# A change to a kernel

A Trainium2 kernel in raw Bass. Each change is traced through the code before it is run; then its result is given, and at the end why.

## The inputs

From the reference program:

~~~python
kernel_name = 'mk_decoder_postln_d1_seqx_r8_6d6fa4'
~~~

The reference program's inputs, by name, type and shape:

~~~text
x: float32 [32, 128, 128]
ctx_1024: float32 [32, 128, 128]
L0_attn_qkv_w: float32 [384, 128]
L0_attn_qkv_b: float32 [384]
L0_attn_out_w: float32 [128, 128]
L0_attn_out_b: float32 [128]
L0_xattn_W_proj: float32 [128, 128]
L0_xattn_b_proj: float32 [128]
L0_ffn_wg: float32 [128, 8]
L0_ffn_W1: float32 [8, 128, 512]
L0_ffn_b1: float32 [8, 512]
L0_ffn_W2: float32 [8, 512, 128]
L0_ffn_b2: float32 [8, 128]
~~~

## The kernel

This version passes the check below. Parts that the changes do not touch are left out, as marked.

~~~python
import math
from contextlib import ExitStack
import concourse.bass as bass
from concourse import mybir
F32 = mybir.dt.float32
BF16 = mybir.dt.bfloat16
U32 = mybir.dt.uint32
ALU = mybir.AluOpType
ACT = mybir.ActivationFunctionType
AX_X = mybir.AxisListType.X
P = 128
FEATURE_EPS = 1e-6
# ... lines 13 to 21 left out
        self.eng, self.sem, self.n = eng, sem, 0
# ... lines 23 to 31 left out
def decoder(nc, x, ctx_in, qkv_w, qkv_b, out_w, out_b, proj_w, proj_b, wg, W1, b1, W2, b2, out):
    B, T, D = x.shape
    E, _, F = W1.shape
    HD = 8
    H = D // HD
    VW = 32
    SLOT = 16
    G = P // VW
    NA = H // G
    N = B * T
    CAP = int(N / E * 1.25) + 1
    ET = CAP // P
    JT = ET + 1
    ROWS = ET * P + 1
    HALVES = [(0, 321), (321, ROWS)]
# ... lines 47 to 59 stand in the diff
    ctx = ExitStack()
    with ctx:
        def sb(name, shape, dt=F32):
            return ctx.enter_context(nc.sbuf_tensor(name, shape, dt))
        def ring(name, n, shape, dt=F32):
            return [sb(f"{name}{k}", shape, dt) for k in range(n)]
        def sem(name):
            return ctx.enter_context(nc.semaphore(name))
        banks = ctx.enter_context(nc.psum_tensor("banks", [P, 8, 512], F32))
        BANKS = {name: used for name, _, used in JOBS}
        def bank(name):
# ... lines 71 to 73 left out
        def pair(name, half):
            lo, hi = BANKS[name][2 * half:2 * half + 2]
            return banks[:, lo:hi + 1:hi - lo, :]
        ident = sb("ident", [P, P])
# ... lines 78 to 83 left out
        zeros = sb("zeros", [P, TRASH * DR // P // 10])
# ... lines 85 to 88 left out
        ones = sb("ones", [P, H])
# ... lines 90 to 104 left out
        b2b = sb("b2b", [P, E, D])
# ... lines 106 to 122 left out
        r1 = sb("r1", [P, D])
# ... lines 124 to 144 left out
        x2 = ring("x2", 4, [P, DR])
# ... lines 146 to 156 left out
        carry = ring("carry", 2, [P, E])
        rc = sb("rc", [P, E])
        rcoh = sb("rcoh", [P, E])
        rank = sb("rank", [P, 1])
        slot0 = sb("slot0", [P, 1])
        slot1 = sb("slot1", [P, 1])
        over = sb("over", [P, 1])
        valid = sb("valid", [P, 1])
        rsum = sb("rsum", [P, 1])
        sidx = ring("sidx", 4, [P, 1], U32)
        w1_sb = ring("w1_sb", 2, [P, F])
# ... lines 168 to 173 stand in the diff
            assert at + 2 * size <= 4 * SC
            parts = [arena[:, at + k * size:at + (k + 1) * size] for k in range(2)]
            if len(shape) == 2:
                parts = [part.rearrange("p (a b) -> p a b", a=shape[0]) for part in parts]
            return parts, at + 2 * size
# ... lines 179 to 184 stand in the diff
        y_bank = max_bank + act_bank
        GROUPS = [(e, tiles) for e in range(E) for tiles in ([[0, 1], [2, 3, 4]] if e < E - 1 else [[0], [1, 2], [3, 4]])]
        r3 = ring("r3", 2, [P, ET, D])
        ot = ring("ot", 4, [P, 3, D])
        unfilled = sb("unfilled", [P, ET])
        idx = ring("idx", 3, [P, ET], U32)
        st3 = sb("st3", [P, 2, 6])
        mv3 = ring("mv3", 2, [P, ET, 2])
        ve3 = ring("ve3", 2, [P, ET])
        rs3 = ring("rs3", 2, [P, ET])
        restT = sb("restT", [P, E])
# ... lines 196 to 202 left out
        gate_in, b2_in, v_bias_in = sem("gate_in"), sem("b2_in"), sem("v_bias_in")
# ... lines 204 to 230 left out
        pv2_full, yx2_done, t2_full, y2_ready = sem("pv2_full"), sem("yx2_done"), sem("t2_full"), sem("y2_ready")
        y2T_full, y2T_done, o2_full, r2_ready = sem("y2T_full"), sem("y2T_done"), sem("o2_full"), sem("r2_ready")
        var2_ready, rstd2_ready, x2_ready = sem("var2_ready"), sem("rstd2_ready"), sem("x2_ready")
        fbs_ready, fb_ready = sem("fbs_ready"), sem("fb_ready")
        fb_out = [sem(f"fb_out{k}") for k in range(2)]
        x2T_full, x2T_done, lg_full, lg_out = sem("x2T_full"), sem("x2T_done"), sem("lg_full"), sem("lg_out")
        logits_ready, esum_ready, oh_ready = sem("logits_ready"), sem("esum_ready"), sem("oh_ready")
        rk_full, rk_out, slot_ready = sem("rk_full"), sem("rk_out"), sem("slot_ready")
        den1_ready, rec1_ready, rec2_ready, mxh_ready = sem("den1_ready"), sem("rec1_ready"), sem("rec2_ready"), sem("mxh_ready")
        st1_ready, mv1_ready, st2_ready, mv2_ready = sem("st1_ready"), sem("mv1_ready"), sem("st2_ready"), sem("mv2_ready")
        lmax_ready, cand_ready, top_ready = sem("lmax_ready"), sem("cand_ready"), sem("top_ready")
        rank_ready, valid_ready = sem("rank_ready"), sem("valid_ready")
        scattered = [sem(f"scattered{k}") for k in range(4)]
        dve_own, pool_own = sem("dve_own"), sem("pool_own")
# ... lines 245 to 250 stand in the diff
        rstd3_ready, ot_ready = sem("rstd3_ready"), sem("ot_ready")
        out_done = [sem(f"out_done{k}") for k in range(4)]
        er_in, rest_full, var_rest, rstd_rest = sem("er_in"), sem("rest_full"), sem("var_rest"), sem("rstd_rest")
        ot_rest, rest_out = sem("ot_rest"), sem("rest_out")
        COPIED = {"xT": [xT_done], "qkv": [v_done], "s1": [s1_out[0]] * 2 + [s1_out[1]] * 2, "pv1": [yx1_done],
                  "t1": [y1_ready], "y1T": [y1T_done], "o1": [r1_ready], "x1T": [x1T_done], "cT": [CE_ready],
                  "s2": [mx_out[0]] * 2 + [mx_out[1]] * 2, "mxT": [mxT_done],
                  "s2t": [p_out[0]] * 2 + [p_out[1]] * 2, "pv2": [yx2_done], "t2": [y2_ready], "y2T": [y2T_done],
                  "o2": [r2_ready], "x2T": [x2T_done], "lg": [lg_out], "rk": [rk_out]}
        CONSTS = 13
        block = ctx.enter_context(nc.Block())
        def at(op, b):
            if 0 <= b < B:
                op(b)
# ... lines 265 to 267 left out
        def _(sp):
            def load(b):
                k = b % RX
                wait(sp, xT_full, b - RX + 1)
                wait(sp, xb_ready, b - RX + 1)
                wait(sp, cT_full, b - RX + 1)
                wait(sp, v2_ready, b - RX + 1)
                sp.dma_start(X[k][:], x[b]).then_inc(x_in[k], 16)
                sp.dma_start(C[k][:], ctx_in[b]).then_inc(x_in[k], 16)
            def fallback(b):
                sp.wait_ge(fb_ready, b + 1)
                sp.dma_start(out[b], fb[b % 2][:]).then_inc(fb_out[b % 2], 16)
            def clear_rows():
                sp.wait_ge(zeros_ready, 1)
                view = buf.rearrange("n d -> (n d)").rearrange("(p f) -> p f", p=P)
                part = TRASH * DR // P // 10
                for k in range(10):
                    sp.dma_start(view[:, k * part:(k + 1) * part], zeros[:]).then_inc(zeros_out, 16)
            sp.dma_start(w_rows[:, 0:3, :], qkv_w.rearrange("(k p) d -> p k d", p=P)).then_inc(qkv_in, 16)
            sp.dma_start(qk_rows[:], qkv_b[0:2 * D].rearrange("(k p) -> k p", p=P)).then_inc(qkv_in, 16)
            load(0)
            sp.dma_start(v_bias[:], qkv_b[2 * D:3 * D].unsqueeze(0).broadcast_to([P, D])).then_inc(v_bias_in, 16)
            load(1)
            sp.dma_start(w_rows[:, 3, :], out_w).then_inc(weights_in, 16)
            sp.dma_start(w_rows[:, 4, :], proj_w).then_inc(weights_in, 16)
            sp.dma_start(b1_rows[:], b1.rearrange("e (k p) -> (e k) p", p=P)).then_inc(weights_in, 16)
            sp.dma_start(outb[:], out_b.unsqueeze(0).broadcast_to([P, D])).then_inc(biases_in, 16)
            sp.dma_start(projb[:], proj_b.unsqueeze(0).broadcast_to([P, D])).then_inc(biases_in, 16)
# ... lines 296 to 322 stand in the diff
                    expert_weights(e + 2)
                if e + 3 < E:
                    sp.wait_ge(y_done, (e + 1) * JT)
                    sp.wait_ge(idx_ready, e + 1)
                    expert_rows(e + 3)
            for k in range(4):
                sp.wait_ge(out_done[k], 16 * sum(len(GROUPS[n][1]) for n in range(k, len(GROUPS), 4)))
            sp.wait_ge(rest_out, 16)
        @block.gpsimd
        def _(pool):
            g = nc.gpsimd
            own = Seq(pool, pool_own)
            diag = dict(pattern=[[-1, P]], channel_multiplier=1, base=0)
            g.memset(ident[:], 0.0).then_inc(consts, 1)
            pool.wait_ge(consts, 1)
            g.affine_select(out=ident[:], in_=ident[:], compare_op=ALU.not_equal, fill=1.0, **diag).then_inc(ident_ready, 1)
            g.memset(minus_half[:], -0.5).then_inc(consts, 1)
            g.memset(identb[:], 0.0).then_inc(consts, 1)
            for mask in (later, earlier):
                g.memset(mask[:], 0.0).then_inc(consts, 1)
            pool.wait_ge(consts, 5)
            g.affine_select(out=identb[:], in_=identb[:], compare_op=ALU.not_equal, fill=1.0, **diag).then_inc(consts, 1)
            g.affine_select(out=later[:], in_=later[:], compare_op=ALU.is_ge, fill=MASKED, base=0,
                            pattern=[[0, NA], [1, P]], channel_multiplier=-1).then_inc(consts, 1)
            g.affine_select(out=earlier[:], in_=earlier[:], compare_op=ALU.is_ge, fill=MASKED, base=0,
                            pattern=[[0, NA], [-1, P]], channel_multiplier=1).then_inc(consts, 1)
            for k in range(4):
# ... lines 350 to 355 stand in the diff
            g.affine_select(out=upto_t[:], in_=upto_t[:], compare_op=ALU.is_ge, fill=0.0, base=0,
                            pattern=[[1, P]], channel_multiplier=-1).then_inc(consts, 1)
            for e in range(E):
                last = g.memset(rank_w[:, e:e + 1], float(E - e))
            last.then_inc(consts, 1)
            pool.wait_ge(consts, CONSTS)
            pool.wait_ge(V2_cleared, 2)
            def op_xb(b):
                landed(pool, b)
                if b == 0:
# ... lines 366 to 368 left out
            def op_v2(b):
                landed(pool, b)
                wait(pool, pv2_full, b - 3)
                g.tensor_copy(by_parity(V2[b % 4]),
                              C[b % RX][:].rearrange("p (s q d) -> p s q d", q=2, d=HD)).then_inc(v2_ready, 1)
            def op_QE(b):
                pool.wait_ge(q_done, b + 1)
                wait(pool, s1_full, b - 1)
                g.tensor_tensor(QE[b % 2][:], qT[b % 2][:].unsqueeze(1).broadcast_to([P, NA, P]),
                                head_mask[:].unsqueeze(2).broadcast_to([P, NA, P]), ALU.mult).then_inc(QE_ready, 1)
# ... lines 379 to 382 left out
            def op_x1(b):
# ... lines 384 to 386 left out
                g.tensor_scalar(x1[b % 4][:], r1[:], mv1[:, 0:1], rs1[:], ALU.subtract, ALU.mult).then_inc(x1_ready, 1)
# ... lines 388 to 394 left out
                wait(pool, fbs_ready, b)
                g.tensor_tensor(rs2[:], ve2[:], minus_half[:, 0:2], ALU.pow).then_inc(rstd2_ready, 1)
            def op_x2(b):
                pool.wait_ge(rstd2_ready, b + 1)
                wait(pool, x2T_full, b - 3)
                wait(pool, fb_ready, b - 3)
                wait(pool, scattered[b % 4], 16 * (b // 4))
                g.tensor_scalar(x2[b % 4][:, 0:D], r2[:], mv2[:, 0:1], rs2[:, 0:1], ALU.subtract, ALU.mult).then_inc(x2_ready, 1)
            def op_scatter(b):
                pool.wait_ge(x2_ready, b + 1)
# ... lines 405 to 410 stand in the diff
            for n in range(DRAIN):
                at(op_x1b, n - 3)
                at(op_v2, n)
                at(op_xb, n - 1)
                at(op_pow1, n - 2)
                at(op_x1, n - 2)
                at(op_pow2, n - 6)
                at(op_x2, n - 6)
                at(op_QE, n)
                at(op_scatter, n - 8)
# ... lines 421 to 466 left out
            def root(n):
                e, tiles = GROUPS[n]
                c0, c1 = tiles[0], tiles[-1] + 1
                pool.wait_ge(var3_ready, n + 1)
                if e >= 2:
                    pool.wait_ge(ot_ready, (e - 1) * ET)
                g.tensor_tensor(rs3[e % 2][:, c0:c1], ve3[e % 2][:, c0:c1], minus_half[:, 0:c1 - c0],
                                ALU.pow).then_inc(rstd3_ready, 1)
            def scatter(n, which):
                e, tiles = GROUPS[n]
                pool.wait_ge(idx_ready, e + 1)
                for t in which:
                    c = tiles[t]
                    pool.wait_ge(ot_ready, e * ET + c + 1)
# ... lines 481 to 512 left out
        def _(pe):
            pe.wait_ge(ident_ready, 1)
            def busy(count):
                for _ in range(count):
                    pe.matmul(banks[:, 7, 0:P], ident[:], ident[:], start=True, stop=True)
            busy(6)
            pe.wait_ge(qkv_in, 32)
            for k in range(3):
                pe.transpose(banks[:, 2, k * P:(k + 1) * P], w_rows[:, k, :], ident[:])
            pe.transpose(banks[:, 2, 3 * P:3 * P + 2], qk_rows[:], ident[0:2, 0:2]).then_inc(setup_full, 1)
            def turn_other_weights():
                pe.wait_ge(weights_in, 48)
                for k in range(2):
                    pe.transpose(banks[:, 1, k * P:(k + 1) * P], w_rows[:, 3 + k, :], ident[:])
                pe.transpose(banks[:, 1, 2 * P:2 * P + E * FC], b1_rows[:], ident[0:E * FC, 0:E * FC]).then_inc(wo_full, 1)
            last_on = {}
            def claim(name, b):
                for used, copied in zip(BANKS[name], COPIED[name]):
                    if used in last_on:
                        pe.wait_ge(*last_on[used])
                    last_on[used] = (copied, b + 1)
            def turned(name, src, rows=P):
                return pe.transpose(bank(name)[0:rows, 0:P], src, ident[:])
            def by_head(name, weights, moved, first=True):
                for a in range(NA):
                    for j, used in enumerate(BANKS[name]):
                        part = slice(VW * j, VW * (j + 1))
                        pe.matmul(banks[:, used, a * P:(a + 1) * P], weights(part, a), moved(part, a),
                                  start=first and a == 0, stop=False, tile_position=(VW * j, 0))
            def by_slot(name, weights, moved):
                for j, used in enumerate(BANKS[name]):
                    part = slice(VW * j, VW * (j + 1))
                    pe.matmul(banks[:, used, :], weights[part, :], moved[part, :, :].rearrange("p a t -> p (a t)"),
                              start=True, stop=False, tile_position=(VW * j, 0))
            lo, hi = slice(0, W2C), slice(W2C, P)
            def masked(used, rows, cols, at_rows, mask):
                view = banks[rows, used, :].rearrange("p (a t) -> p a t", a=NA)
                return pe.matmul(view[:, :, cols], identb[at_rows, at_rows], mask, start=False, stop=True,
                                 tile_position=(at_rows.start, rows.start))
            def causal_masks(half):
                b0, b1 = BANKS["s1"][2 * half:2 * half + 2]
# ... lines 554 to 557 left out
            def window_masks(name, half):
                b0, b1 = BANKS[name][2 * half:2 * half + 2]
# ... lines 560 to 584 left out
            def values(name, b, scored, V, ready):
                for half in range(2):
                    pe.wait_ge(ready[half], b + 1)
                    for q in range(2):
                        for s in range(G):
                            h = 2 * (G * half + s) + q
                            mm = pe.matmul(bank(name)[VW * s:VW * (s + 1), half * P:(half + 1) * P], V[:, h, :],
                                           scored[:, h // NA, h % NA, :], start=q == 0, stop=q == 1,
                                           tile_position=(0, VW * s))
                return mm
# ... lines 595 to 598 left out
            def by_token(name, src):
                for j in range(2):
                    mm = pe.transpose(bank(name)[:, j * P:(j + 1) * P], src[:, j, :], ident[:])
                return mm
# ... lines 603 to 641 left out
            def op_pv2(b):
                claim("pv2", b)
                pe.wait_ge(v2_ready, b + 1)
                values("pv2", b, P2[b % 2], V2[b % 4], p_out).then_inc(pv2_full, 1)
# ... lines 646 to 657 left out
            def op_x2T(b):
                claim("x2T", b)
                pe.wait_ge(x2_ready, b + 1)
                turned("x2T", x2[b % 4][:, 0:D]).then_inc(x2T_full, 1)
# ... lines 662 to 672 left out
            for n in range(DRAIN):
# ... lines 674 to 691 left out
                at(op_s2t, n - 3)
                at(op_rk, n - 8)
                if n == 2:
                    busy(5)
                at(op_x1T, n - 2)
                at(op_pv1, n - 1)
                at(op_s2, n - 2)
                at(op_y2T, n - 5)
                if n == 1:
                    busy(2)
                at(op_t1, n - 1)
# ... lines 703 to 708 stand in the diff
            op_o2(B - 8)
            op_o1(B - 4)
            op_qkv(B - 2)
            op_cT(B - 4)
            op_t2(B - 6)
            op_mxT(B - 5)
            op_s2t(B - 5)
            op_rk(B - 10)
            op_x1T(B - 4)
            op_pv1(B - 3)
            op_s2(B - 4)
# ... lines 720 to 784 left out
            op_s2t(B - 1)
            op_lg(B - 4)
            op_rk(B - 5)
            op_o2(B - 2)
            op_pv2(B - 1)
            op_rk(B - 4)
            op_x2T(B - 3)
            op_t2(B - 1)
            op_y2T(B - 1)
            op_lg(B - 3)
# ... lines 795 to 827 stand in the diff
                            pe.wait_ge(y_done, (e - 1) * JT + 3 + j % 4)
                        pe.matmul(act_bank[j % 4][:, 0:r1 - r0], w1_sb[e % 2][:, f * P:(f + 1) * P],
                                  ebT[e % 2][:, r0:r1], start=True, stop=True).then_inc(h_full, 1)
            def odd_rows(e, last):
                return pe.matmul(dve_bank[0][0:E, 0:D], odd_part[:, e, :], parts[:, e, :], start=(e == 0), stop=last)
# ... lines 833 to 838 stand in the diff
                        if k == 0:
                            mm = pe.matmul(y_bank[k][VW * f:VW * (f + 1), 0:D], hT[e % 2][:, f, ROWS - VW:ROWS],
                                           w2_sb[e % 2][:, f, :], start=True, stop=True, tile_position=(0, VW * f))
                        else:
# ... lines 843 to 852 stand in the diff
            pe.wait_ge(y_done, (E - 1) * JT + 1)
            for e in range(E):
                mm = odd_rows(e, e == E - 1)
            mm.then_inc(rest_full, 1)
        @block.scalar
        def _(act):
            def copied(dst, name, done):
                nc.scalar.copy(dst[:], bank(name)[:, 0:P]).then_inc(done, 1)
            def op_s1e(b, half):
                act.wait_ge(s1_full if half else s1_half, b + 1)
                wait(act, pv1_full, b - 1)
                to = A1[b % 2][:, 2 * half:2 * half + 2]
                at_bank = pair("s1", half).rearrange("p j (a t) -> p j a t", a=NA)
                if b < 2:
                    nc.scalar.activation(to[:, :, :, 0:W2C], at_bank[:, :, :, 0:W2C], ACT.Relu, scale=first_half[:])
                else:
                    nc.scalar.activation(to[0:W2C, :, :, 0:W2C], at_bank[0:W2C, :, :, 0:W2C], ACT.Relu)
                nc.scalar.activation(to[:, :, :, W2C:P], at_bank[:, :, :, W2C:P], ACT.Relu).then_inc(s1_out[half], 1)
# ... lines 871 to 878 left out
            def op_CE(b):
                act.wait_ge(cT_full, b + 1)
                wait(act, s2t_full, b - 3)
                for a in range(NA):
                    last = nc.scalar.activation(CE[b % 4][:, a, :], bank("cT")[:, 0:P], ACT.Copy,
                                                scale=head_mask[:, a:a + 1])
# ... lines 885 to 889 left out
            def op_p(b, half):
                act.wait_ge(s2t_full if half else s2t_half, b + 1)
                wait(act, pv2_full, b - 1)
                nc.scalar.activation(P2[b % 2][:, 2 * half:2 * half + 2].rearrange("p j a t -> p j (a t)"),
                                     pair("s2t", half), ACT.Exp, scale=SCALE).then_inc(p_out[half], 1)
# ... lines 895 to 898 left out
            def op_yx2(b):
                act.wait_ge(pv2_full, b + 1)
# ... lines 901 to 910 left out
            def op_lexp(b):
                act.wait_ge(logits_ready, b + 1)
                wait(act, slot_ready, b - 1)
                nc.scalar.activation(lexp[b % 2][:], lg[b % 2][:], ACT.Exp, bias=nlmax[b % 2][:],
                                     accum_out=esum[b % 2][:]).then_inc(esum_ready, 1)
            def op_fb(b):
# ... lines 917 to 919 left out
                nc.scalar.activation(fb[b % 2][:], x2[b % 4][:, 0:D], ACT.Copy, scale=fbs[b % 4][:]).then_inc(
# ... lines 921 to 928 left out
            for tile in V2:
                for q in range(2):
                    last = nc.scalar.copy(tile[:, q:H:2, SLOT * q + HD], ones[:, 0:H // 2])
# ... lines 932 to 934 left out
            for n in range(DRAIN):
                at(op_s1e0, n - 1)
                at(op_s1e1, n - 1)
                at(op_mxTe, n - 3)
                at(op_CE, n - 2)
                at(op_lexp, n - 8)
                at(op_p0, n - 3)
                at(op_p1, n - 3)
                at(op_fb, n - 8)
                at(op_yx1, n - 1)
# ... lines 945 to 950 stand in the diff
            op_CE(B - 4)
            op_p0(B - 5)
            op_p1(B - 5)
            op_yx1(B - 3)
            op_y2Te(B - 7)
            op_x2Te(B - 9)
            op_yx2(B - 5)
            op_lexp(B - 10)
            op_s1e1(B - 2)
            op_s1e0(B - 2)
# ... lines 961 to 994 left out
            op_lexp(B - 6)
            op_y2Te(B - 2)
            op_mxTe(B - 1)
            op_fb(B - 7)
            op_lexp(B - 5)
            op_p0(B - 1)
            op_p1(B - 1)
            op_fb(B - 6)
            op_yx2(B - 1)
            op_fb(B - 5)
# ... lines 1005 to 1018 stand in the diff
                    for half, (r0, r1) in enumerate(HALVES):
                        j = 2 * FC * e + 2 * f + half
                        act.wait_ge(h_full, j + 1)
                        if j % (2 * FC) == 0 and e >= 2:
                            act.wait_ge(y_full, (e - 1) * JT)
                        nc.scalar.activation(hT[e % 2][:, f, r0:r1], act_bank[j % 4][:, 0:r1 - r0], ACT.Gelu,
                                             bias=b1T[:, e * FC + f:e * FC + f + 1]).then_inc(h_done, 1)
        @block.vector
        def _(dve):
            v = nc.vector
            own = Seq(dve, dve_own)
            v.memset(zeros[:], 0.0).then_inc(zeros_ready, 1)
            v.memset(ones[:], 1.0).then_inc(zeros_ready, 1)
# ... lines 1032 to 1042 left out
            own.mark(v.tensor_reduce(lane[:], ident[:].rearrange("p (j r) -> p r j", j=G), AX_X, ALU.add))
# ... lines 1044 to 1051 left out
            def other_constants():
# ... lines 1053 to 1056 left out
                v.tensor_scalar(minus_head[:], lane_pair[:].unsqueeze(2).broadcast_to([P, NA, P]), -1.0, None,
                                ALU.mult).then_inc(wo_done, 1)
                own.mark(v.memset(odd_part[:], 0.0))
                own.wait()
                own.mark(v.tensor_copy(odd_part[:].rearrange("p a b -> p (a b)")[:, 0:E * E:E + 1],
                                       lane[:, VW - 1:VW].broadcast_to([P, E])))
# ... lines 1063 to 1091 left out
            def op_n1(b):
                dve.wait_ge(rec1_ready, b + 1)
                wait(dve, y1T_full, b - 1)
                v.tensor_tensor(y1[b % 2][:], by_head("t1")[:, :, 0:HD], rden1[:].unsqueeze(2).broadcast_to([P, H, HD]),
                                ALU.mult).then_inc(y1_ready, 1)
# ... lines 1097 to 1100 left out
            def op_n2(b):
                dve.wait_ge(rec2_ready, b + 1)
                wait(dve, y2T_full, b - 1)
                v.tensor_tensor(y2[b % 2][:], by_head("t2")[:, :, 0:HD], rden2[:].unsqueeze(2).broadcast_to([P, H, HD]),
                                ALU.mult).then_inc(y2_ready, 1)
            def op_res1(b):
# ... lines 1107 to 1109 left out
                v.tensor_tensor(r1[:], bank("o1")[:, 0:D], xb[b % 4][:], ALU.add).then_inc(r1_ready, 1)
            def op_st1(b):
                dve.wait_ge(r1_ready, b + 1)
                v.bn_stats(st1[:], r1[:]).then_inc(st1_ready, 1)
# ... lines 1114 to 1130 left out
            def op_ve2(b):
# ... lines 1132 to 1134 left out
                v.tensor_scalar(ve2[:, 1:2], mv2[:, 1:2], 1.0 + LN_EPS, LN_EPS * LN_EPS, ALU.mult, ALU.add).then_inc(
                    var2_ready, 1)
            def op_fbs(b):
                dve.wait_ge(rstd2_ready, b + 1)
                wait(dve, fb_ready, b - 3)
                v.scalar_tensor_tensor(out=fbs[b % 4][:], in0=rs2[:, 1:2], scalar=ve2[:, 0:1], in1=rs2[:, 0:1], op0=ALU.mult,
                                       op1=ALU.mult).then_inc(fbs_ready, 1)
            def op_mx(b, half):
                dve.wait_ge(s2_full if half else s2_half, b + 1)
                wait(dve, mxs_ready, b - 1)
                v.tensor_reduce(mx[b % 2][:, 8 * half:8 * half + 8].rearrange("p (j a) -> p j a", a=NA),
                                pair("s2", half).rearrange("p j (a t) -> p j a t", a=NA), AX_X, ALU.max).then_inc(mx_out[half], 1)
# ... lines 1147 to 1166 left out
            def op_lg3(b):
                dve.wait_ge(lmax_ready, b + 1)
                v.tensor_scalar(nlmax[b % 2][:], lmax[:], -1.0, None, ALU.mult).then_inc(logits_ready, 1)
                wait(dve, oh_ready, b)
                v.scalar_tensor_tensor(out=cand[:], in0=lg[b % 2][:], scalar=lmax[:], in1=rank_w[:], op0=ALU.is_ge,
                                       op1=ALU.mult).then_inc(cand_ready, 1)
# ... lines 1173 to 1175 left out
            def op_lg5(b):
                dve.wait_ge(top_ready, b + 1)
                wait(dve, rk_full, b - 1)
                v.tensor_scalar(oh[b % 2][:], cand[:], top[b % 2][:], None, ALU.is_equal).then_inc(oh_ready, 1)
            def op_rk1(b):
                k = b % 2
                dve.wait_ge(rk_full, b + 1)
                wait(dve, valid_ready, b)
                v.tensor_tensor(rc[:], bank("rk")[:, 0:E], carry[k][:], ALU.add)
                v.tensor_tensor(carry[1 - k][:], bank("rk")[:, E:2 * E], carry[k][:], ALU.add).then_inc(rk_out, 1)
                v.tensor_scalar(slot0[:], top[k][:], -float(CAPP), float(E * CAPP - 1), ALU.mult, ALU.add)
            def op_rk2(b):
                dve.wait_ge(rk_out, b + 1)
                v.tensor_tensor_reduce(rcoh[:], rc[:], oh[b % 2][:], 1.0, 0.0, ALU.mult, ALU.add, rank[:]).then_inc(
                    rank_ready, 1)
            def op_rk3(b):
                dve.wait_ge(esum_ready, b + 1)
                wait(dve, slot_ready, b)
                v.reciprocal(rsum[:], esum[b % 2][:])
                dve.wait_ge(rank_ready, b + 1)
                v.tensor_scalar(over[:], rank[:], float(CAP), BIG, ALU.is_gt, ALU.mult)
                v.tensor_tensor(slot1[:], slot0[:], rank[:], ALU.add)
                v.tensor_scalar(valid[:], rank[:], float(CAP), None, ALU.is_le).then_inc(valid_ready, 1)
            def op_rk4(b):
# ... lines 1200 to 1205 stand in the diff
                v.tensor_tensor(x2[b % 4][:, GATE:GATE + 1], rsum[:], valid[:], ALU.mult).then_inc(slot_ready, 1)
            def copied(dst, name, done):
                v.tensor_copy(dst[:], bank(name)[:, 0:P]).then_inc(done, 1)
            def op_y1Te(b):
                dve.wait_ge(y1T_full, b + 1)
                wait(dve, o1_full, b - 1)
                copied(y1T[b % 2], "y1T", y1T_done)
            def op_xTe(b):
                dve.wait_ge(xT_full, b + 1)
                wait(dve, qkv_full, b - 1)
                copied(xT[b % 2], "xT", xT_done)
# ... lines 1217 to 1220 left out
            for n in range(DRAIN):
# ... lines 1222 to 1242 left out
                at(op_rk1, n - 8)
                at(op_x1Te, n - 2)
                at(op_v, n)
                if n == 0:
                    other_constants()
                at(op_rk2, n - 8)
                at(op_rk3, n - 8)
                at(op_rk4, n - 8)
                at(op_fbs, n - 6)
                at(op_mx0, n - 2)
                at(op_den1, n - 1)
# ... lines 1254 to 1259 stand in the diff
            op_mxs(B - 5)
            op_res1(B - 4)
            op_res2(B - 8)
            op_lg1(B - 10)
            op_st1(B - 4)
            op_mv1(B - 4)
            op_ve1(B - 4)
            op_k(B - 2)
            op_lg2(B - 10)
            op_rec2(B - 6)
            op_lg3(B - 10)
# ... lines 1271 to 1313 left out
            op_rk4(B - 10)
# ... lines 1315 to 1320 left out
            op_rk4(B - 9)
# ... lines 1322 to 1345 left out
            op_rk4(B - 8)
# ... lines 1347 to 1384 left out
            op_rk4(B - 7)
# ... lines 1386 to 1401 left out
            op_rk4(B - 6)
# ... lines 1403 to 1411 left out
            op_lg5(B - 4)
            op_res2(B - 2)
            op_rk3(B - 5)
            op_st2(B - 2)
            op_rk4(B - 5)
            op_rk1(B - 4)
            op_mv2(B - 2)
            op_ve2(B - 2)
            op_rec2(B - 1)
            op_n2(B - 1)
            op_rk2(B - 4)
            op_lg1(B - 3)
            op_rk3(B - 4)
            op_lg2(B - 3)
            op_res2(B - 1)
            op_fbs(B - 2)
            op_st2(B - 1)
            op_lg3(B - 3)
            op_mv2(B - 1)
            op_lg4(B - 3)
            op_ve2(B - 1)
            op_lg1(B - 2)
            op_lg5(B - 3)
            op_lg2(B - 2)
            op_lg3(B - 2)
            op_rk1(B - 3)
            op_lg4(B - 2)
            op_rk4(B - 4)
            op_rk2(B - 3)
            op_lg5(B - 2)
            op_rk3(B - 3)
            op_rk1(B - 2)
            op_rk4(B - 3)
            op_rk2(B - 2)
            op_rk3(B - 2)
            op_lg1(B - 1)
            op_lg2(B - 1)
            op_lg3(B - 1)
            op_lg4(B - 1)
            op_lg5(B - 1)
            op_rk4(B - 2)
            op_rk1(B - 1)
# ... lines 1454 to 1467 stand in the diff
                v.tensor_copy(ebT[e % 2][:, 4 * P:ET * P], dve_bank[1][:, 0:P]).then_inc(t_done, 1)
            def scatter_rows(to, left, token):
                own.mark(v.tensor_scalar(left, token, 0.0, BIG, ALU.is_equal, ALU.mult))
                own.wait()
                return v.scalar_tensor_tensor(out=to, in0=token, scalar=-1.0, in1=left, op0=ALU.add, op1=ALU.add)
            def token_rows(e):
                for k in range(4):
                    left = [len(tiles) for n, (of, tiles) in enumerate(GROUPS) if n % 4 == k and of < e - 2]
                    if left:
                        dve.wait_ge(out_done[k], 16 * sum(left))
                scatter_rows(idx[e % 3][:], unfilled[:], EB[e % 3][:, :, TOKEN]).then_inc(idx_ready, 1)
            def gated(e):
                dve.wait_ge(eb_in[e % 3], 16 * (e // 3 + 1))
                for c in range(ET):
                    mark = own.mark(v.scalar_tensor_tensor(
                        out=xg[e % 2][:, c, :], in0=b2b[:, e, :], scalar=EB[e % 3][:, c, GATE:GATE + 1],
                        in1=EB[e % 3][:, c, 0:D], op0=ALU.mult, op1=ALU.add))
                return mark
            def parts_copied(e):
                dve.wait_ge(y_full, e * JT + 1)
                v.tensor_copy(parts[:, e, :], y_bank[0][:, 0:D]).then_inc(y_done, 1)
            def summed(e, c, gate_mark):
                dve.wait_ge(y_full, e * JT + 2 + c)
                own.wait(gate_mark)
                if c == 0 and e >= 2:
                    dve.wait_ge(ot_ready, (e - 1) * ET)
                v.scalar_tensor_tensor(out=r3[e % 2][:, c, :], in0=y_bank[1 + c][:, 0:D],
                                       scalar=EB[e % 3][:, c, GATE:GATE + 1], in1=xg[e % 2][:, c, :],
                                       op0=ALU.mult, op1=ALU.add).then_inc(y_done, 1)
            def stats(e, c):
                dve.wait_ge(y_done, e * JT + 2 + c)
# ... lines 1499 to 1508 left out
            def scaled(n):
# ... lines 1510 to 1514 left out
                for t, c in enumerate(tiles):
                    v.tensor_scalar(ot[n % 4][:, t, :], r3[e % 2][:, c, :], mv3[e % 2][:, c, 0:1], rs3[e % 2][:, c:c + 1],
                                    ALU.subtract, ALU.mult).then_inc(ot_ready, 1)
            def rest_gated():
                dve.wait_ge(er_in, 16)
                scatter_rows(idxr[:], unfilledr[:], ER[:, TOKEN:TOKEN + 1])
                return own.mark(v.scalar_tensor_tensor(out=xgr[:], in0=b2r[:], scalar=ER[:, GATE:GATE + 1],
                                                       in1=ER[:, 0:D], op0=ALU.mult, op1=ALU.add))
            def rest_summed(gate_mark):
                dve.wait_ge(rest_full, 1)
                own.wait(gate_mark)
                own.mark(v.scalar_tensor_tensor(out=r3r[:], in0=dve_bank[0][0:E, 0:P], scalar=ER[:, GATE:GATE + 1],
                                                in1=xgr[:], op0=ALU.mult, op1=ALU.add))
# ... lines 1528 to 1530 left out
                own.mark(v.bn_aggr(mvr[:], str_[:]))
                own.wait()
                v.tensor_scalar(ver[:], mvr[:, 1:2], LN_EPS, None, ALU.add).then_inc(var_rest, 1)
            dve.wait_ge(b2_in, 32)
            rows_turned(0)
            for e in range(E):
                if e > 0:
                    spread_of(e - 1, ET - 1, stats(e - 1, ET - 1))
                gate_mark = gated(e)
                token_rows(e)
                if e == 0:
# ... lines 1542 to 1556 stand in the diff
            for c in range(ET):
                summed(E - 1, c, gate_mark)
                spread_of(E - 1, c, stats(E - 1, c))
                if c == 1:
                    scaled(2 * E - 2)
            scaled(2 * E - 1)
            rest_summed(rest_mark)
            scaled(2 * E)
            dve.wait_ge(rstd_rest, 1)
            v.tensor_scalar(otr[:], r3r[:], mvr[:, 0:1], rsr[:], ALU.subtract, ALU.mult).then_inc(ot_rest, 1)
_INS = ['x', 'ctx_1024', 'L0_attn_qkv_w', 'L0_attn_qkv_b', 'L0_attn_out_w', 'L0_attn_out_b',
# ... lines 1568 to 1584 left out
~~~

## The check

Each version is built for the chip and then run in the instruction-level simulator with its race detector on. The run must end, and the outputs must be finite and agree with the reference within bounds. A version can fail by a data race, a semaphore race, a deadlock, NaN or inf, wrong values, a read of memory that it has not written, or a refusal by the build. The simulator fills memory that was never written with NaN and refuses most reads of bytes that still belong to an earlier tile.

## Change 1, to the kernel above

~~~diff
--- before.py
+++ after.py
@@ -47,13 +47,13 @@
     CAPP = 656
     TRASH = E * CAPP
     FC = F // P
-    WARM = 28
     SCALE = float(HD) ** -0.5
     BIG = 1e6
     W2C = P // 2
     RX = 6
     LAST = 8
     DRAIN = 30
+    LATE = B - 4
     assert B == 32 and T == P and D == P and CAP == ROWS <= CAPP
     GATE, TOKEN, DR = D, D + 1, D + 2
     buf = nc.dram_tensor("expert_in", [TRASH, DR], F32, kind="Internal").ap()
@@ -168,6 +168,9 @@
         w2_sb = ring("w2_sb", 2, [P, FC, D])
         EB = ring("EB", 3, [P, ET, DR])
         ER = sb("odd_rows", [E, DR])
+        ER0 = sb("odd_row_0", [1, DR])
+        slot_of = sb("slot_of", [P, ROWS])
+        minus_slot = sb("minus_slot", [P, B - LATE])
         b2r = sb("b2r", [E, D])
         def late(at, shape):
             size = math.prod(shape)
@@ -179,6 +182,7 @@
         ebT, end = late(0, [ROWS])
         hT, end = late(end, [FC, ROWS])
         xg, end = late(end, [ET, D])
+        hot = [hT[1][:, k, :] for k in range(B - LATE)]
         act_bank = [banks[:, k, :] for k in range(4)]
         max_bank = [banks[:, 4 + k, :] for k in range(2)]
         dve_bank = [banks[:, 6 + k, :] for k in range(2)]
@@ -245,6 +249,8 @@
         w_in = [sem(f"w_in{k}") for k in range(2)]
         eb_in = [sem(f"eb_in{k}") for k in range(3)]
         t_full, t_done = sem("t_full"), sem("t_done")
+        early_in, early_turned = sem("early_in"), sem("early_turned")
+        slots_ready, hot_square, hot_ready, hot_last = sem("slots_ready"), sem("hot_square"), sem("hot_ready"), sem("hot_last")
         h_full, h_done = sem("h_full"), sem("h_done")
         y_full, y_done = sem("y_full"), sem("y_done")
         idx_ready, var3_ready = sem("idx_ready"), sem("var3_ready")
@@ -296,27 +302,36 @@
             sp.dma_start(wg_sb[:], wg).then_inc(gate_in, 16)
             for b in range(2, 4):
                 load(b)
-            for n in range(B + LAST + 1):
-                at(load, n + 4)
-                if n == 0:
-                    clear_rows()
-                    sp.dma_start(b2b[:], b2.unsqueeze(0).broadcast_to([P, E, D])).then_inc(b2_in, 16)
-                    sp.dma_start(b2r[:], b2).then_inc(b2_in, 16)
-                at(fallback, n - 8)
             def expert_weights(e):
                 sp.dma_start(w1_sb[e % 2][:], W1[e]).then_inc(w_in[e % 2], 16)
                 sp.dma_start(w2_sb[e % 2][:], W2[e].rearrange("(c p) d -> p c d", p=P)).then_inc(w_in[e % 2], 16)
             def expert_rows(e):
                 sp.dma_start(EB[e % 3][:], buf[e * CAPP:e * CAPP + ET * P, :].rearrange("(p c) d -> p c d", c=ET)).then_inc(
                     eb_in[e % 3], 16)
-            expert_weights(0)
-            expert_weights(1)
+            def early_rows():
+                for k in range(4):
+                    sp.wait_ge(scattered[k], 16 * (LATE // 4))
+                sp.dma_start(EB[2][:], buf[0:ET * P, :].rearrange("(p c) d -> p c d", c=ET)).then_inc(early_in, 16)
+                sp.dma_start(ER0[:], buf[ET * P:ROWS, :]).then_inc(early_in, 16)
+            for n in range(B + LAST + 1):
+                at(load, n + 4)
+                if n == B - 3:
+                    expert_weights(0)
+                    expert_weights(1)
+                if n == LATE + 7:
+                    early_rows()
+                if n == 0:
+                    clear_rows()
+                    sp.dma_start(b2b[:], b2.unsqueeze(0).broadcast_to([P, E, D])).then_inc(b2_in, 16)
+                    sp.dma_start(b2r[:], b2).then_inc(b2_in, 16)
+                at(fallback, n - 8)
             for k in range(4):
                 sp.wait_ge(scattered[k], 16 * (B // 4))
             expert_rows(0)
             sp.dma_start(ER[:], buf.rearrange("(e c) d -> e c d", c=CAPP)[:, ET * P, :]).then_inc(er_in, 16)
-            for e in range(1, 3):
-                expert_rows(e)
+            expert_rows(1)
+            sp.wait_ge(early_turned, 1)
+            expert_rows(2)
             for e in range(E):
                 if e + 2 < E:
                     sp.wait_ge(y_full, (e + 1) * JT)
@@ -350,6 +365,9 @@
                 last = g.iota(x2[k][:, TOKEN:TOKEN + 1], pattern=[[0, 1]], base=1 + k * P, channel_multiplier=1,
                               allow_small_or_imprecise_dtypes=True)
             last.then_inc(consts, 1)
+            g.memset(slot_of[:, ET * P:ROWS], float(ET * P))
+            g.iota(slot_of[:, 0:ET * P], pattern=[[1, ET], [ET, P]], base=0, channel_multiplier=0,
+                   allow_small_or_imprecise_dtypes=True).then_inc(slots_ready, 1)
             g.memset(upto_t[:], 1.0).then_inc(consts, 1)
             g.memset(onesb[:], 1.0).then_inc(consts, 1)
             pool.wait_ge(consts, 11)
@@ -405,6 +423,8 @@
                 pool.wait_ge(slot_ready, b + 1)
                 if b == 0:
                     pool.wait_ge(zeros_out, 16 * 10)
+                if b == LATE:
+                    pool.wait_ge(early_in, 32)
                 g.indirect_dma_start(out=buf, out_offset=bass.IndirectOffsetOnAxis(ap=sidx[b % 4][:], axis=0),
                                      in_=x2[b % 4][:], in_offset=None, bounds_check=TRASH - 1,
                                      oob_is_err=False).then_inc(scattered[b % 4], 16)
@@ -703,6 +723,29 @@
                 at(op_x2T, n - 7)
                 at(op_pv2, n - 3)
                 at(op_s1, n)
+            def claim_rows():
+                for used in (4, 5):
+                    pe.wait_ge(*last_on[used])
+            def early_rows():
+                pe.wait_ge(early_in, 32)
+                for c in range(ET):
+                    for half, (r0, r1) in enumerate(HALVES):
+                        c0, c1 = max(c * P, r0), min((c + 1) * P, r1)
+                        if c0 < c1:
+                            pe.matmul(max_bank[half][:, c0 - r0:c1 - r0], EB[2][:, c, 0:D], ident[:, c0 - c * P:c1 - c * P],
+                                      start=False, stop=False)
+                pe.matmul(max_bank[1][:, ET * P - HALVES[1][0]:ROWS - HALVES[1][0]], ER0[:, 0:D], ident[0:1, 0:1],
+                          start=False, stop=False).then_inc(early_turned, 1)
+            def late_rows(b, half):
+                if b < B - 1:
+                    pe.wait_ge(hot_ready, b - LATE + 1)
+                else:
+                    pe.wait_ge(hot_last, half + 1)
+                r0, r1 = HALVES[half]
+                mm = pe.matmul(max_bank[half][:, 0:r1 - r0], x2[b % 4][:, 0:D], hot[b - LATE][:, r0:r1],
+                               start=(b == LATE), stop=(b == B - 1))
+                if b == B - 1:
+                    mm.then_inc(t_full, 1)
             op_y1T(B - 4)
             op_lg(B - 10)
             op_xT(B - 2)
@@ -795,33 +838,43 @@
             op_o2(B - 1)
             op_x2T(B - 2)
             op_lg(B - 2)
+            claim_rows()
+            late_rows(B - 4, 0)
             op_rk(B - 3)
+            late_rows(B - 4, 1)
             op_rk(B - 2)
             op_x2T(B - 1)
             op_lg(B - 1)
+            early_rows()
             op_rk(B - 1)
+            late_rows(B - 3, 0)
+            late_rows(B - 3, 1)
+            late_rows(B - 2, 0)
+            late_rows(B - 1, 0)
+            late_rows(B - 2, 1)
+            late_rows(B - 1, 1)
             pe.wait_ge(slot_ready, B)
             pe.wait_ge(fb_ready, B)
             pe.wait_ge(esum_ready, B)
-            for _ in range(WARM):
-                pe.matmul(act_bank[0][:, 0:P], ident[:], ident[:], start=True, stop=True)
             def turn_rows(e):
                 pe.wait_ge(eb_in[e % 3], 16 * (e // 3 + 1))
                 for n, (c0, c1) in enumerate([(0, 4), (4, ET)]):
-                    if e > 0:
-                        pe.wait_ge(t_done, 2 * e - 1 + n)
+                    pe.wait_ge(t_done, 2 * e - 1 + n)
                     for c in range(c0, c1):
                         mm = pe.transpose(dve_bank[n][:, (c - c0) * P:(c - c0 + 1) * P], EB[e % 3][:, c, 0:D], ident[:])
-                    if e == 0 and n == 1:
+                    if e == 1 and n == 1:
                         pe.wait_ge(er_in, 16)
                         mm = pe.transpose(dve_bank[n][:, P:P + E], ER[:, 0:D], ident[0:E, 0:E])
                     mm.then_inc(t_full, 1)
             def first_layer(e):
-                pe.wait_ge(t_done, 2 * e + 2)
+                if e > 0:
+                    pe.wait_ge(t_done, 2 * e + 2)
                 pe.wait_ge(w_in[e % 2], 32 * (e // 2 + 1))
                 for f in range(FC):
                     for half, (r0, r1) in enumerate(HALVES):
                         j = 2 * FC * e + 2 * f + half
+                        if j < 2:
+                            pe.wait_ge(t_done, j + 1)
                         if j >= 4:
                             pe.wait_ge(h_done, j - 3)
                         if e > 0 and j < 2 * FC * e + 4:
@@ -833,6 +886,8 @@
             def second_layer(e):
                 pe.wait_ge(h_done, 2 * FC * (e + 1))
                 for k in range(JT):
+                    if e == 0 and k == JT - 1:
+                        turn_rows(1)
                     if e > 0 and k < 2:
                         pe.wait_ge(y_done, (e - 1) * JT + k + 1)
                     for f in range(FC):
@@ -843,10 +898,9 @@
                             mm = pe.matmul(y_bank[k][:, 0:D], hT[e % 2][:, f, (k - 1) * P:k * P],
                                            w2_sb[e % 2][:, f, :], start=(f == 0), stop=(f == FC - 1))
                     mm.then_inc(y_full, 1)
-            turn_rows(0)
             for e in range(E):
                 first_layer(e)
-                if e + 1 < E:
+                if 0 < e < E - 1:
                     turn_rows(e + 1)
                 second_layer(e)
             pe.wait_ge(t_done, 2 * E)
@@ -945,6 +999,14 @@
                 at(op_y2Te, n - 5)
                 at(op_x2Te, n - 7)
                 at(op_yx2, n - 3)
+            def op_hot(b):
+                to = hot[b - LATE]
+                act.wait_ge(slots_ready, 1)
+                act.wait_ge(pv2_full, B)
+                act.wait_ge(slot_ready, b + 1)
+                nc.scalar.activation(to, slot_of[:], ACT.Square, bias=minus_slot[:, b - LATE:b - LATE + 1]).then_inc(hot_square, 1)
+                act.wait_ge(hot_square, b - LATE + 1)
+                nc.scalar.activation(to, to, ACT.Relu, scale=-1.0, bias=ones[:, 0:1]).then_inc(hot_ready, 1)
             op_s1e0(B - 3)
             op_s1e1(B - 3)
             op_mxTe(B - 5)
@@ -1005,14 +1067,17 @@
             op_x2Te(B - 3)
             op_lexp(B - 4)
             op_y2Te(B - 1)
+            op_hot(B - 4)
             op_x2Te(B - 2)
             op_lexp(B - 3)
             op_fb(B - 4)
             op_lexp(B - 2)
             op_fb(B - 3)
             op_x2Te(B - 1)
+            op_hot(B - 3)
             op_fb(B - 2)
             op_lexp(B - 1)
+            op_hot(B - 2)
             op_fb(B - 1)
             for e in range(E):
                 for f in range(FC):
@@ -1200,6 +1265,8 @@
                 dve.wait_ge(valid_ready, b + 1)
                 wait(dve, scattered[b % 4], 16 * (b // 4))
                 v.tensor_tensor(sidx[b % 4][:], slot1[:], over[:], ALU.add)
+                if LATE <= b < B - 1:
+                    v.tensor_scalar(minus_slot[:, b - LATE:b - LATE + 1], slot1[:], -1.0, None, ALU.mult)
                 if b >= 4:
                     token = x2[b % 4][:, TOKEN:TOKEN + 1]
                     v.tensor_scalar(token, token, float(4 * P), None, ALU.add)
@@ -1254,6 +1321,12 @@
                 at(op_rec1, n - 1)
                 at(op_n1, n - 1)
                 at(op_mx1, n - 2)
+            def op_hot(half):
+                dve.wait_ge(slots_ready, 1)
+                dve.wait_ge(pv2_full, B)
+                dve.wait_ge(valid_ready, B)
+                r0, r1 = HALVES[half]
+                v.tensor_scalar(hot[B - 1 - LATE][:, r0:r1], slot_of[:, r0:r1], slot1[:], None, ALU.is_equal).then_inc(hot_last, 1)
             op_y1Te(B - 4)
             op_mxh(B - 5)
             op_xTe(B - 2)
@@ -1454,14 +1527,21 @@
             op_rk2(B - 1)
             op_fbs(B - 1)
             op_rk3(B - 1)
+            op_hot(0)
             op_rk4(B - 1)
+            op_hot(1)
             def rows_turned(e):
                 dve.wait_ge(t_full, 2 * e + 1)
                 if e >= 2:
                     dve.wait_ge(h_full, 2 * FC * (e - 1))
+                if e == 0:
+                    for half, (r0, r1) in enumerate(HALVES):
+                        dve.wait_ge(t_full, half + 1)
+                        v.tensor_copy(ebT[0][:, r0:r1], max_bank[half][:, 0:r1 - r0]).then_inc(t_done, 1)
+                    return
                 v.tensor_copy(ebT[e % 2][:, 0:4 * P], dve_bank[0][:, 0:4 * P]).then_inc(t_done, 1)
                 dve.wait_ge(t_full, 2 * e + 2)
-                if e == 0:
+                if e == 1:
                     own.mark(v.tensor_copy(restT[:], dve_bank[1][:, P:P + E]))
                     own.wait()
                 v.tensor_copy(ebT[e % 2][:, ET * P:ROWS], restT[:, e:e + 1])
@@ -1542,15 +1622,20 @@
                     rest_mark = rest_gated()
                 else:
                     scaled(2 * e - 1)
-                if e + 1 < E:
+                if 0 < e < E - 1:
                     rows_turned(e + 1)
                 parts_copied(e)
                 if e == E - 1:
                     break
+                if e == 0:
+                    for c in range(2):
+                        summed(e, c, gate_mark)
+                    rows_turned(1)
                 for c in range(ET):
                     if c > 0:
                         mark = stats(e, c - 1)
-                    summed(e, c, gate_mark)
+                    if e > 0 or c > 1:
+                        summed(e, c, gate_mark)
                     if c > 0:
                         spread_of(e, c - 1, mark)
                 scaled(2 * e)
~~~

### Trace

1. The diff, hunk by hunk.
- Constants: `WARM` goes, `LATE = B - 4` = 28.
- SBUF: `ER0` [1, DR], `slot_of` [P, ROWS], `minus_slot` [P, 4]; `hot` aliases `hT[1][:, k, :]`, k = 0..3.
- Semaphores: `early_in`, `early_turned`, `slots_ready`, `hot_square`, `hot_ready`, `hot_last`.
- SP: weights load at n = 29, `early_rows` at n = 35 into `EB[2]` and `ER0`, `expert_rows(2)` behind `early_turned`.
- Pool: fills `slot_of`; scatter 28 waits for `early_in` 32.
- PE: `claim_rows`, `early_rows`, `late_rows` on banks 4 and 5; `turn_rows(0)` goes; `turn_rows(1)` moves into `second_layer(0)`.
- ACT: `op_hot` for batches 28, 29, 30.
- DVE: `minus_slot` in `op_rk4`, `op_hot(half)` for batch 31, `rows_turned(0)` from banks 4 and 5, `rows_turned(1)` after two sums.

2. Sizes. `HALVES` ends at ROWS = 641, so ET = 5 and JT = 6. CAP = 641 with N = 4096 gives E = 8. The halves are 321 and 320 columns, each within one 512-word bank.

3. Do slots and columns agree? The iota `pattern=[[1, ET], [ET, P]]` puts c + 5p at column c*128 + p. `early_rows` puts `EB[2][p, c]`, which is row 5p + c, at the same column through `ident`. For c = 2 the split is 256..321 and 321..384. Row 640 lands at column 319 of half 1. Expert 0 has top = 8, so slot0 = -8*656 + 8*656 - 1 = -1 and slots begin at 0. `Relu(1 - (s - slot)^2)` is 1 at equality and at most 0 otherwise. The values agree.

4. Can the early load race with scatters? SP waits `scattered[k]` at 16*7 = 112 for each k, which is batches 0..27. Scatter 28 waits `early_in` 32, the sum of two full DMA increments. The read of `buf` is closed on both sides, and scatter 27 precedes scatter 28 on Pool, so SP and Pool do not wait on each other here. `EB[2]` is overwritten only after `early_turned`.

5. PSUM accumulation. `start=(b == LATE)` makes `late_rows(28, half)` the only clearing matmul of each bank. It writes every column of the half, and `early_rows` follows both of them. The Trainium skill's PSUM page says later matmuls without the clear add where the bit is set, so the sum would be right. Whether op_rk, op_lg or op_x2T uses bank 4 or 5 depends on `JOBS`, which is left out.

6. When does ACT's first `op_hot` become ready? ACT's tail reads `op_lexp(B - 4)`, `op_y2Te(B - 1)`, `op_hot(B - 4)`, `op_x2Te(B - 2)`. With b = 28 it executes `act.wait_ge(slot_ready, b + 1)`, so `slot_ready` must be 29. The only printed increment is the last line of `op_rk4`, once per batch, so DVE must have finished `op_rk4(28)`.

7. What precedes `op_rk4(B - 4)` on DVE? The printed tail is `op_lg1(B - 2)`, `op_lg5(B - 3)`, `op_lg2(B - 2)`, `op_lg3(B - 2)`, `op_rk1(B - 3)`, `op_lg4(B - 2)`, `op_rk4(B - 4)`. The diff leaves that order alone. `op_rk1(29)` starts with `dve.wait_ge(rk_full, b + 1)`, which needs `rk_full` at 30. DVE executes its stream in order, so `op_rk4(28)` is behind that wait.

8. Who brings `rk_full` to 30? It is the rank matmul of batch 29, PE's `op_rk(B - 3)`. The PE tail is now `op_lg(B - 2)`, `claim_rows()`, `late_rows(B - 4, 0)`, `op_rk(B - 3)`. The body of `op_rk` is left out, but its semaphore is fixed by `op_rk1`'s wait: with one `op_rk` per batch, the thirtieth is the call after `late_rows`.

9. What does `late_rows(28, 0)` wait for? Since b < B - 1, it executes `pe.wait_ge(hot_ready, b - LATE + 1)`, that is `hot_ready` at 1. The first increment of `hot_ready` is the Relu at the end of ACT's `op_hot(28)`. That instruction is behind `slot_ready` 29.

10. The chain closes on itself. PE `late_rows(28, 0)` needs ACT `op_hot(28)`. That needs DVE `op_rk4(28)`, queued behind `op_rk1(29)`. That needs PE `op_rk(29)`, queued behind `late_rows(28, 0)`. Could another increment meet any of the three waits? `hot_ready` is incremented only in ACT's `op_hot`, first by batch 28. `slot_ready` stands at 28 after `op_rk4(27)`. `rk_full` stands at 29 after `op_rk(28)`. No timing opens the cycle.

11. A second loop appears through ACT alone. `op_x2Te(B - 2)` sits behind `op_hot(28)`, and its copy feeds PE's `op_lg(30)`. DVE's `op_lg1(30)` precedes `op_rk4(28)`. The bodies of `op_lg` and `op_lg1` are left out, so this loop is probable from the names and `COPIED`, while step 10 rests on printed waits.

12. The other hot rows. `op_hot(29)` follows `op_x2Te(31)`, and of the rank matmuls `op_rk4(29)` needs only those up to `op_rk(30)` before it. On PE `op_rk(30)` precedes `late_rows(29, 0)`. `op_hot(30)` needs `op_rk4(30)`, which stands before `op_rk1(31)`. Only batch 28 is placed too early.

13. The expert phase, had it been reached. `t_full` goes 1, 2 from `late_rows(31, ·)`; DVE answers with `t_done` 1, 2, which free banks 4 and 5 before `second_layer(0)` writes them as `y_bank[0]` and `y_bank[1]`. `turn_rows(1)` gives `t_full` 3 and 4 before the last `y_full` of expert 0, and DVE takes them after two sums. `first_layer(1)` then finds `t_done` 4. That order is free of a cycle.

14. The aliasing of `hot` on `hT[1]` is guarded by `pv2_full` B, though the arena's earlier tenants are in left-out lines. Its reuse by the Gelu of expert 1 follows `h_full`, which PE gives after `late_rows`.

15. Weighing. The cycle of step 10 lies in the drain before any expert work, and is met on every schedule. The data paths checked show no earlier fault in printed lines, and the bank assignment stays unseen. The forecast is that PE, ACT and DVE stop with `hot_ready` 0, `slot_ready` 28 and `rk_full` 29, and the run does not end.

Verdict before the run: it deadlocks (chance of passing: 3 in 100).

### Result

The version deadlocked.

~~~text
DeadlockException: Deadlock detected!
simulate(): machine quiescent with 11 timeline(s) still parked — deadlock:
  Core 0: ACT waits for DVE, DVE waits for PE, PE waits for ACT.
  Core 0: ACT is stuck at I-8863 (Activation, kernel.py:1007): slot_ready (Sem186) is 28 and must be >= 29. DVE I-12228 (TensorTensor, kernel.py:1273) would add 1, but comes 16 instructions after I-12205, where DVE is stuck; 3 more instructions would add to it.
  Core 0: DVE is stuck at I-12205 (EventSemaphore, just before kernel.py:1228): lg_full (Sem179) is 30 and must be >= 31. PE I-7052 (Matmult, kernel.py:687) would add 1, but PE is stuck at it; 1 more instruction would add to it.
  Core 0: PE is stuck at I-7052 (Matmult, kernel.py:687): x2T_done (Sem178) is 30 and must be >= 31. ACT I-8868 (TensorCopy, kernel.py:914) would add 1, but comes 3 instructions after I-8863, where ACT is stuck; 1 more instruction would add to it.
  Core 0: PL is stuck at I-1407 (EventSemaphore, just before kernel.py:428): slot_ready (Sem186) is 28 and must be >= 29. DVE I-12228 (TensorTensor, kernel.py:1273) would add 1, but comes 16 instructions after I-12205, where DVE is stuck; 3 more instructions would add to it.
  Core 0: SP is stuck at I-309 (DMACopy, kernel.py:285): fb_ready (Sem174) is 28 and must be >= 29. ACT I-8875 (Activation, kernel.py:974) would add 1, but c
~~~

## Trying a fix

Step 11's loop stopped it: ACT lacks `slot_ready` 29, DVE `lg_full` 31, PE `x2T_done` 31. Step 10's loop waits behind it. Both calls must move: `op_hot(B - 4)` behind `op_lexp(B - 2)`, which already waits for `slot_ready` 29, and `late_rows(B - 4, 0)` behind `op_rk(B - 3)`.

~~~diff
--- before.py
+++ after.py
@@ -839,7 +839,7 @@
             op_x2T(B - 2)
             op_lg(B - 2)
+            op_rk(B - 3)
             claim_rows()
             late_rows(B - 4, 0)
-            op_rk(B - 3)
             late_rows(B - 4, 1)
             op_rk(B - 2)
@@ -1068,9 +1068,9 @@
             op_lexp(B - 4)
             op_y2Te(B - 1)
-            op_hot(B - 4)
             op_x2Te(B - 2)
             op_lexp(B - 3)
             op_fb(B - 4)
             op_lexp(B - 2)
+            op_hot(B - 4)
             op_fb(B - 3)
             op_x2Te(B - 1)
~~~

ACT copies x2T of batch 30 before its hot row, and PE issues the rank matmul of batch 29 before it waits for `hot_ready` 1. DVE can then reach `op_rk4(B - 4)`, and the later hot rows keep an acyclic order. Clearing matmuls still precede `early_rows`. The remaining risk is a fault that the deadlock hid: a left-out user of banks 4 and 5, an arena tenant, or a race in the expert phase. Chance of passing: 83 in 100.

The patched version passed the check.

The run confirms the build, the values and an order without a deadlock in the simulator; the patched version was not run on a chip. The patch cures both loops and keeps the early load. It gives up the place of the first hot row ahead of ACT's calls from `op_x2Te(B - 2)` to `op_lexp(B - 2)`, and that of its matmul ahead of `op_rk(B - 3)`. No run tested either hunk, or the move of `claim_rows()`, alone. "Both calls must move" is too strong: by the printed order, `op_rk4(B - 4)` could instead move ahead of `op_lg1(B - 2)`, which opens both loops.

## Why change 1 failed

The deciding rule, from the code and the message, is that each engine issues in order behind its waits. The Trainium skill makes ACT and DVE strict FIFO and keeps matmuls in program order, so a chip would hang too (not run). The late `op_rk4(B - 4)` also stood in the passing kernel, but there ACT first waited for it after `op_x2Te(B - 2)`, and PE had no `late_rows`.

The trace in hindsight. The outcome was right, but the cycle ranked first was not the one met. Step 6 found the deciding wait, and step 11 named the reported loop as probable, because it rested on left-out bodies; the message confirms it.

Step 15 is false: "The cycle of step 10 lies in the drain before any expert work, and is met on every schedule". PE stops at `op_lg(B - 2)`, before `late_rows(B - 4, 0)`, and DVE at `op_lg1(B - 2)`, before `op_rk1(B - 3)`, so step 10's waits on PE and DVE are not reached; only ACT's wait on `slot_ready` is.

Step 10's cycle is real in the printed order. The patched version lacks it, since PE's `op_rk(B - 3)` now precedes `late_rows(B - 4, 0)`. The bank doubt of step 5 produced no failure in the passing run.

To carry over. When a new wait is put into the middle of an engine's hand-ordered tail, list everything queued behind it, and check that no instruction ahead of its producer on the other engine needs any of that, directly or through a third engine.
